# A change to a kernel

A Trainium2 kernel in Tile for eight cores. Each change is traced through the code before it is run; then its result is given, and at the end why.

## The inputs

From the reference program:

~~~python
kernel_name = 'mk_cond_seq_d2_seqx_r4_0ddc69'
~~~

The reference program's inputs, by name, type and shape, before any split over the cores:

~~~text
x: bfloat16 [4, 512, 256]
cond_1024: bfloat16 [4, 256]
L0_cond_ln1_w: bfloat16 [256]
L0_cond_ln1_b: bfloat16 [256]
L0_cond_ln2_w: bfloat16 [256]
L0_cond_ln2_b: bfloat16 [256]
L0_cond_wq: bfloat16 [256, 256]
L0_cond_bq: bfloat16 [256]
L0_cond_wk: bfloat16 [256, 256]
L0_cond_bk: bfloat16 [256]
L0_cond_wv: bfloat16 [256, 256]
L0_cond_bv: bfloat16 [256]
L0_cond_wo: bfloat16 [256, 256]
L0_cond_bo: bfloat16 [256]
L0_cond_wt_attn: bfloat16 [256, 512]
L0_cond_bt_attn: bfloat16 [512]
L0_cond_wt_ffn: bfloat16 [256, 512]
L0_cond_bt_ffn: bfloat16 [512]
L0_cond_w1: bfloat16 [256, 1024]
L0_cond_b1: bfloat16 [1024]
L0_cond_w2: bfloat16 [1024, 256]
L0_cond_b2: bfloat16 [256]
L1_cond_Wm: bfloat16 [256, 1536]
L1_cond_bm: bfloat16 [1536]
L1_cond_Lam_re: bfloat16 [64]
L1_cond_Lam_im: bfloat16 [64]
L1_cond_B_re: bfloat16 [64, 256]
L1_cond_B_im: bfloat16 [64, 256]
L1_cond_C_re: bfloat16 [256, 64]
L1_cond_C_im: bfloat16 [256, 64]
L1_cond_D_diag: bfloat16 [256]
L1_cond_log_step: bfloat16 [64]
L1_cond_Wc: bfloat16 [256, 512]
L1_cond_bc: bfloat16 [512]
L1_cond_W1: bfloat16 [256, 1024]
L1_cond_b1: bfloat16 [1024]
L1_cond_W2: bfloat16 [1024, 256]
L1_cond_b2: bfloat16 [256]
~~~

## The kernel

This version passes the check below.

~~~python
import contextlib
import ml_dtypes
import numpy as np
from concourse import bass, mybir
F32 = mybir.dt.float32
BF = mybir.dt.bfloat16
I32 = mybir.dt.int32
AF = mybir.ActivationFunctionType
ALU = mybir.AluOpType
AX = mybir.AxisListType
ENG = mybir.EngineType
EPS = 1e-5
MAGIC = 12582912.0
TWO_PI = float(2 * np.pi * (1 - 1e-6))
def input_shard_spec():
    return {
        "x": (("core_a", "core_b"), None, None),
        "cond_1024": (("core_a", "core_b"), None),
    }
def _consts():
    c = np.zeros((128, 450), np.float32)
    c[:, 0:128] = np.eye(128)
    for p in range(128):
        c[p, 128 + (p + 64) % 128] = 1.0
    c[0, 256:384] = 1.0
    for h in range(2):
        c[:, 384 + 32 * h:400 + 32 * h] = np.arange(1, 17)
        c[:, 400 + 32 * h:416 + 32 * h] = 16 * np.arange(16) + 256 * h
    c[0:64, 448] = 1.0
    c[64:, 448] = -1.0
    c[:, 449] = 1.0
    return c.astype(ml_dtypes.bfloat16)
def _selector():
    c = np.zeros((8, 2, 4, 128), np.float32)
    for r in range(8):
        c[r, r // 4, r % 4, :] = 1.0
    return c.reshape(8, 1024).astype(ml_dtypes.bfloat16)
def kernel(tc, ins, outs):
    nc = tc.nc
    out = outs[0]
    V, S, G, P = nc.vector, nc.scalar, nc.gpsimd, nc.tensor
    with contextlib.ExitStack() as es:
        sb = es.enter_context(tc.tile_pool(name="sb", bufs=1))
        wk2 = es.enter_context(tc.tile_pool(name="wk2", bufs=2))
        wk4 = es.enter_context(tc.tile_pool(name="wk4", bufs=4))
        PS = bass.MemoryType.PSUM
        pp = es.enter_context(tc.tile_pool(name="pp", bufs=1, space=PS))
        wkp9 = es.enter_context(tc.tile_pool(name="wkp9", bufs=9))
        es.enter_context(tc.manual_schedule())
        def T(name, shape, dtype=F32):
            return sb.tile(shape, dtype, name=name)
        def wview(key):
            return ins[key][:, :].rearrange("(t p) n -> p t n", p=128)
        def rview(key, lo=0, n=None):
            r = ins[key][:] if n is None else ins[key][lo:lo + n]
            return r.rearrange("(o n) -> o n", o=1)
        def chunks(key, lo=0, n=None):
            r = ins[key][:] if n is None else ins[key][lo:lo + n]
            return r.rearrange("(t p) -> t p", p=128)
        cst = T("cst", [128, 450], BF)
        ident = cst[:, 0:128]
        swp = cst[:, 128:256]
        e0 = cst[:, 256:384]
        sg = cst[:, 448:449]
        RC1 = T("RC1", [128, 128], BF)
        RC2 = T("RC2", [128, 128], BF)
        BP = T("BP", [128, 1280], BF)
        SEL = T("SEL", [128, 2, 512], BF)
        BC = T("BC", [128, 2, 128], BF)
        wqp = T("wqp", [128, 2, 16, 32], BF)
        wkp = T("wkp", [128, 2, 16, 32], BF)
        RC0 = T("RC0", [8, 128], BF)
        bS = [pp.tile([128, 512], F32, name=f"bS{i}") for i in range(3)]
        bT = [pp.tile([128, 512], F32, name=f"bT{i}") for i in range(4)]
        bA = pp.tile([128, 512], F32, name="bA")
        QM = T("QM", [128, 4, 2, 256], BF)
        Ms = T("Ms", [128, 8, 128], BF)
        Vau = T("Vau", [128, 4, 16, 17], BF)
        ones1 = T("ones1", [1, 1], BF)
        mhalf = T("mhalf", [128, 2])
        mone = T("mone", [128, 1])
        ebase = T("ebase", [128, 1])
        hsel = T("hsel", [128, 2])
        V.memset(wqp[:], 0.0)
        V.memset(ones1[:], 1.0)
        V.memset(RC1[:], 0.0)
        V.memset(RC1[32:36, :].rearrange("p (j d) -> p j d", d=32)[:, :, 16:17], 1.0)
        V.memset(mhalf[:], -0.5)
        V.memset(RC2[:], 0.0)
        V.memset(wkp[:], 0.0)
        V.memset(ebase[:], float(np.e))
        V.memset(mone[:], -1.0)
        V.memset(hsel[:, 0:1], 0.0)
        V.memset(hsel[:, 1:2], 1.0)
        V.memset(BC[:], 0.0)
        V.memset(BP[:], 0.0)
        x_sb = T("x_sb", [128, 4, 256], BF)
        cond_r = T("cond_r", [1, 256], BF)
        R3 = T("R3", [3, 64], BF)
        wta = T("wta", [128, 2, 512], BF)
        wk_s = T("wk_s", [128, 2, 256], BF)
        wq_s = T("wq_s", [128, 2, 256], BF)
        wv_s = T("wv_s", [128, 2, 256], BF)
        wo_s = T("wo_s", [128, 2, 256], BF)
        wtf = T("wtf", [128, 2, 512], BF)
        Wm_s = T("Wm_s", [128, 2, 1536], BF)
        Wc_s = T("Wc_s", [128, 2, 512], BF)
        w1_s = T("w1_s", [128, 2, 1024], BF)
        w2_s = T("w2_s", [128, 8, 256], BF)
        W1_s = T("W1_s", [128, 2, 1024], BF)
        W2_s = T("W2_s", [128, 8, 256], BF)
        Bst = T("Bst", [128, 256], BF)
        Cst = T("Cst", [128, 2, 3, 64], BF)
        B2_r = T("B2_r", [1, 256], BF)
        cdram = nc.inline_tensor(_consts(), name="cst_tab")
        sdram = nc.inline_tensor(_selector(), name="sel_tab")
        D = nc.sync.dma_start
        Dg = G.dma_start
        def padded(t):
            return t.rearrange("p (j d) -> p j d", d=32)[:, :, 0:16]
        D(out=x_sb[:], in_=ins["x"][0].rearrange("(t p) d -> p t d", p=128))
        S.dma_start(out=cond_r[:], in_=ins["cond_1024"][:, :])
        D(out=cst[:], in_=cdram[:, :])
        D(out=wta[:], in_=wview("L0_cond_wt_attn"))
        Dg(out=RC0[0:4, :], in_=chunks("L0_cond_bt_attn"))
        Dg(out=RC0[4:6, :], in_=chunks("L0_cond_ln1_w"))
        Dg(out=RC0[6:8, :], in_=chunks("L0_cond_ln1_b"))
        for i, key in enumerate(("L1_cond_log_step", "L1_cond_Lam_im", "L1_cond_Lam_re")):
            D(out=R3[i:i + 1, :], in_=rview(key))
        D(out=wk_s[:], in_=wview("L0_cond_wk"))
        D(out=wq_s[:], in_=wview("L0_cond_wq"))
        D(out=padded(RC1[0:4, :]), in_=ins["L0_cond_bq"][:].rearrange("(g j d) -> g j d", g=4, j=4))
        D(out=padded(RC1[32:36, :]), in_=ins["L0_cond_bk"][:].rearrange("(g j d) -> g j d", g=4, j=4))
        D(out=BP[0:1, 0:256], in_=rview("L0_cond_bv"))
        D(out=wv_s[:], in_=wview("L0_cond_wv"))
        D(out=wtf[:], in_=wview("L0_cond_wt_ffn"))
        D(out=Wm_s[:], in_=wview("L1_cond_Wm"))
        D(out=Wc_s[:], in_=wview("L1_cond_Wc"))
        D(out=RC2[18:20, :], in_=chunks("L0_cond_ln2_w"))
        D(out=RC2[20:22, :], in_=chunks("L0_cond_ln2_b"))
        D(out=RC2[22:24, :], in_=chunks("L1_cond_D_diag"))
        D(out=BP[0:1, 768:1024], in_=rview("L1_cond_bm", 1280, 256))
        D(out=W2_s[:], in_=wview("L1_cond_W2"))
        D(out=B2_r[:], in_=rview("L1_cond_b2"))
        D(out=Bst[0:64, :], in_=ins["L1_cond_B_re"][:, :])
        D(out=Bst[64:128, :], in_=ins["L1_cond_B_im"][:, :])
        D(out=Cst[:, :, 0, :], in_=wview("L1_cond_C_re"))
        D(out=Cst[:, :, 1, :], in_=wview("L1_cond_C_im"))
        D(out=wo_s[:], in_=wview("L0_cond_wo"))
        D(out=BP[0:1, 256:512], in_=rview("L0_cond_bo"))
        D(out=w1_s[:], in_=wview("L0_cond_w1"))
        D(out=w2_s[:], in_=wview("L0_cond_w2"))
        D(out=BP[0:1, 512:768], in_=rview("L0_cond_b2"))
        D(out=W1_s[:], in_=wview("L1_cond_W1"))
        D(out=BC[0:8, 1, :], in_=chunks("L1_cond_b1"))
        half_v = V.partition_id() & 1
        G.memset(Ms[:], 0.0)
        half_g = G.partition_id() & 1
        slot = V.partition_id() & 6
        hm = T("hm", [128, 1])
        rv = T("rv", [128, 8, 2])
        evs = [T(f"ev{q}", [128, 8, 256], BF) for q in range(2)]
        yo = [T(f"yo{q}", [128, 256], BF) for q in range(2)]
        cc = es.enter_context(tc.collective(replica_groups=[list(range(8))], shared_outs=[rv[:], evs[0][:], evs[1][:]], sems=3))
        def gts(o, a, s1, op0, s2=None, op1=None, eng=None):
            eng = eng or G
            if op1 is None:
                eng.tensor_scalar(out=o, in0=a, scalar1=s1, scalar2=None, op0=op0)
            else:
                eng.tensor_scalar(out=o, in0=a, scalar1=s1, scalar2=s2, op0=op0, op1=op1)
        def gtt(o, a, b, op, eng=None):
            (eng or G).tensor_tensor(out=o, in0=a, in1=b, op=op)
        mv1 = T("mv1", [128, 4, 2])
        rs1 = T("rs1", [128, 4])
        ve1 = T("ve1", [128, 4])
        xh = T("xh", [128, 4, 256], BF)
        tT = T("tT", [128, 2], BF)
        r0 = T("r0", [128, 8])
        r1 = T("r1", [128, 36])
        wz = wqp[:].rearrange("p a b c -> p (a b c)")
        def warmup(n):
            for _ in range(n):
                P.matmul(bS[2][:], wz[:, 0:128], wz[:, 0:512], start=True, stop=True)
        S.preload_act_table_set("trig_and_small")
        warmup(5)
        half_pe = P.partition_id() & 1
        for c in range(2):
            P.matmul(bA[:, c:c + 1], cond_r[0:1, c * 128:(c + 1) * 128], ones1[:], start=True, stop=True)
        S.copy(tT[:], bA[:, 0:2])
        warmup(2)
        for b in range(2):
            sts = []
            for t in (2 * b, 2 * b + 1):
                st = wk4.tile([128, 6], F32, name="st")
                V.bn_stats(out=st[:], in_=x_sb[:, t, :])
                sts.append(st)
            for t in (2 * b, 2 * b + 1):
                V.bn_aggr(out=mv1[:, t, :], in_=sts[t % 2][:])
            gts(ve1[:, 2 * b:2 * b + 2], mv1[:, 2 * b:2 * b + 2, 1], EPS, ALU.add, eng=V)
            gtt(rs1[:, 2 * b:2 * b + 2], ve1[:, 2 * b:2 * b + 2], mhalf[:, 0:2], ALU.pow)
        c1p = bT[0]
        for i in range(4):
            for k in range(2):
                P.matmul(c1p[:, i:i + 1], wta[:, k, i * 128:(i + 1) * 128], tT[:, k:k + 1], start=(k == 0), stop=(k == 1))
        P.matmul(bT[2][:, 0:8], RC0[:], cst[0:8, 0:8], start=True, stop=True)
        S.copy(r0[:], bT[2][:, 0:8])
        lam = T("lam", [128, 3])
        for o in (0, 64):
            P.matmul(bT[1][o:o + 64, 0:3], R3[:], cst[0:3, 0:3], start=True, stop=True)
        S.copy(lam[:], bT[1][:, 0:3])
        warmup(1)
        tTb = T("tTb", [128, 2, 128], BF)
        md1 = T("md1", [128, 4])
        m1 = T("m1", [128, 4])
        tmp1 = T("tmp1", [128, 2])
        bq4 = T("bq4", [128, 4])
        bkc = r1[:, 32:36]
        dtc = T("dtc", [128, 1])
        th = T("th", [128, 1])
        ph = T("ph", [128, 2, 32])
        phr = T("phr", [128, 2, 32])
        E = T("E", [128, 2, 32])
        cs1 = E[:, :, 0]
        lr, li = lam[:, 2:3], lam[:, 1:2]
        lrc = T("lrc", [128, 1])
        it1 = T("it1", [128, 256])
        gtt(dtc[:], ebase[:], lam[:, 0:1], ALU.pow)
        gts(th[:], li, dtc[:], ALU.mult, float(1.0 / (2 * np.pi)), ALU.mult)
        gts(ph[:, 1, :], cst[:, bass.ds(half_g * 32 + 384, 32)], th[:], ALU.mult)
        gts(ph[:, 0, :], ph[:, 1, :], 0.25, ALU.add)
        gts(phr[:], ph[:], MAGIC, ALU.add, MAGIC, ALU.subtract)
        gtt(ph[:], ph[:], phr[:], ALU.subtract)
        xnT = T("xnT", [128, 2, 512], BF)
        tps_ = [bS[b][:].rearrange("p (d q) -> p d q", d=2) for b in range(2)]
        def xhat(b):
            for t in (2 * b, 2 * b + 1):
                V.tensor_scalar(out=xh[:, t, :], in0=x_sb[:, t, :], scalar1=mv1[:, t, 0:1], scalar2=rs1[:, t:t + 1],
                                op0=ALU.subtract, op1=ALU.mult)
                for d in range(2):
                    P.matmul(tps_[b][:, d, (t % 2) * 128:(t % 2 + 1) * 128], xh[:, t, d * 128:(d + 1) * 128], ident, start=True, stop=True)
        def xn_ev(b):
            cs_ = slice(b * 256, b * 256 + 256)
            S.activation(xnT[:, 0, cs_], tps_[b][:, 0, :], AF.Identity, scale=m1[:, 0:1], bias=m1[:, 2:3])
            V.tensor_scalar(out=xnT[:, 1, cs_], in0=tps_[b][:, 1, :], scalar1=m1[:, 1:2], scalar2=m1[:, 3:4], op0=ALU.mult, op1=ALU.add)
        warmup(1)
        S.copy(wkp[:, :, :, 0:16], wk_s[:].rearrange("p t (h d) -> p t h d", d=16))
        V.tensor_tensor(out=md1[:], in0=c1p[:, 0:4], in1=r0[:, 0:4], op=ALU.add)
        V.scalar_tensor_tensor(out=m1[:, 0:2], in0=md1[:, 2:4], scalar=1.0, in1=r0[:, 4:6], op0=ALU.add, op1=ALU.mult)
        V.scalar_tensor_tensor(out=tmp1[:], in0=md1[:, 2:4], scalar=1.0, in1=r0[:, 6:8], op0=ALU.add, op1=ALU.mult)
        V.tensor_tensor(out=m1[:, 2:4], in0=tmp1[:], in1=md1[:, 0:2], op=ALU.add)
        xhat(0)
        P.matmul(bT[3][:, 0:36], RC1[:], cst[:, 0:36], start=True, stop=True)
        P.matmul(bS[2][:], ident, x_sb[:, 0:2, :].rearrange("p a b -> p (a b)"), start=True, stop=True)
        xhat(1)
        S.copy(wqp[:, :, :, 0:16], wq_s[:].rearrange("p t (h d) -> p t h d", d=16))
        xn_ev(0)
        S.copy(r1[:], bT[3][:, 0:36])
        gts(bq4[:], r1[:, 0:4], 0.25, ALU.mult)
        G.memset(Vau[:, :, :, 16:17], 1.0)
        xn_ev(1)
        for _ in range(2):
            P.matmul(bS[2][:], ident, x_sb[:, 0:2, :].rearrange("p a b -> p (a b)"), start=True, stop=True)
        G.memset(QM[:], 0.0)
        G.memset(SEL[:], 0.0)
        Dg(out=RC2[0:4, :], in_=chunks("L0_cond_bt_ffn"))
        Dg(out=RC2[4:14, :], in_=chunks("L1_cond_bm", 0, 1280))
        Dg(out=RC2[14:18, :], in_=chunks("L1_cond_bc"))
        D(out=SEL[0:8, :, :].rearrange("p a b -> p (a b)"), in_=sdram[:, :])
        D(out=BC[0:8, 0, :], in_=chunks("L0_cond_b1"))
        QT = T("QT", [128, 4, 256], BF)
        KA = T("KA", [128, 4, 512], BF)
        QA = T("QA", [128, 8, 128], BF)
        def kproj(g, bank):
            for k in range(2):
                P.matmul(bank[:], wkp[:, k, 4 * g:4 * g + 4, :].rearrange("p h d -> p (h d)"), xnT[:, k, :], start=(k == 0), stop=(k == 1))
        def qproj(g, bank):
            for k in range(2):
                P.matmul(bank[:, 0:256], wqp[:, k, 4 * g:4 * g + 4, :].rearrange("p h d -> p (h d)"),
                         xnT[:, k, bass.ds(half_pe * 256, 256)], start=(k == 0), stop=(k == 1))
        def k_ev(g, bank):
            S.activation(KA[:, g, :], bank[:], AF.Identity, bias=bkc[:, g:g + 1])
        def q_ev(g, bank):
            V.tensor_scalar(out=QT[:, g, :], in0=bank[:, 0:256], scalar1=0.25, scalar2=bq4[:, g:g + 1], op0=ALU.mult, op1=ALU.add)
        def q_mask(g):
            for i in range(2):
                p = slice(32 * (i + 1), 32 * (i + 2))
                G.tensor_copy(out=QM[p, g, i, :], in_=QT[p, g, :])
        def vproj(tt, bank):
            vp = bank[:].rearrange("p (i n) -> p i n", i=2)
            for i in range(2):
                t = 2 * tt + i
                P.matmul(vp[:, i, :], e0, BP[:, 0:256], start=True, stop=False)
                for k in range(2):
                    P.matmul(vp[:, i, :], xnT[:, k, t * 128:(t + 1) * 128], wv_s[:, k, :], start=False, stop=(k == 1))
        def v_ev(tt, bank):
            S.copy(Vau[:, 2 * tt:2 * tt + 2, :, 0:16], bank[:].rearrange("p (t h d) -> p t h d", t=2, d=16))
        def smm(u, j, full=False):
            if u > 7:
                return
            qt, g = u // 4, u % 4
            sbk = bS[(4 * u + j) % 3]
            if full:
                P.matmul(sbk[:], QM[:, g, j - 1, qt * 128:(qt + 1) * 128], KA[:, g, :], start=True, stop=True)
            else:
                p = slice(32 * j, 32 * j + 32)
                P.matmul(sbk[:], QT[p, g, qt * 128:(qt + 1) * 128], KA[p, g, :], start=True, stop=True)
        def smax(u, j):
            if u > 7:
                return
            V.tensor_reduce(out=Ms[:, u, 32 * j + 16:32 * j + 17], in_=bS[(4 * u + j) % 3][:], axis=AX.X, op=ALU.max, negate=True)
        def aug(u):
            qt, g = u // 4, u % 4
            qa = bT[1][:, 0:128]
            P.matmul(qa, ident, QT[:, g, qt * 128:(qt + 1) * 128], start=True, stop=False)
            P.matmul(qa, Ms[:, u, :], ident, start=False, stop=True)
            S.copy(QA[:, u, :], qa)
        def sc_mm(u, js):
            g = u % 4
            for k in range(4):
                for j in js:
                    p = slice(32 * j, 32 * j + 32)
                    P.matmul(bT[j][:, k * 128:(k + 1) * 128], KA[p, g, k * 128:(k + 1) * 128], QA[p, u, :], start=True, stop=True)
        def sc_exp(u, js):
            for j in js:
                PT = wkp9.tile([128, 4, 128], BF, name="PT")
                S.activation(PT[:], bT[j][:].rearrange("p (k q) -> p k q", k=4), AF.Exp)
                pts[(u, j)] = PT
        pts = {}
        A = bA[:, 0:272].rearrange("p (h d) -> p h d", d=17)
        def av(u, js):
            g = u % 4
            for j in js:
                h = 4 * g + j
                PT = pts.pop((u, j))
                for k in range(4):
                    P.matmul(A[:, h, :], PT[:, k, :], Vau[:, k, h, :], start=(k == 0), stop=(k == 3))
        def fill(n):
            for _ in range(n):
                P.matmul(bA[:, 320:512], ident, KA[:, 0, 0:192], start=True, stop=True)
        md = T("md", [128, 18])
        q1 = T("q1", [128, 18])
        m2 = T("m2", [128, 4])
        m4 = T("m4", [128, 4])
        diagG = T("diagG", [128, 2, 128], BF)
        diagD = T("diagD", [128, 2, 128], BF)
        CS = T("CS", [128, 2, 256])
        Crp = T("Crp", [128, 2, 256], BF)
        rc = T("rc", [128, 1])
        BT = T("BT", [128, 2, 256], BF)
        Wc1 = T("Wc1", [128, 256], BF)
        Wc2 = T("Wc2", [128, 256], BF)
        W2g = T("W2g", [128, 8, 256], BF)
        zl = T("zl", [128, 256])
        Pl = T("Pl", [128, 2, 256], BF)
        uT = T("uT", [128, 2, 256], BF)
        Y = [bS[2][:, 0:256], bS[1][:, 0:256]]
        def ln_a(Yt):
            st = wk4.tile([128, 6], F32, name="st")
            V.bn_stats(out=st[:], in_=Yt)
            mv = wk4.tile([128, 2], F32, name="mv")
            V.bn_aggr(out=mv[:], in_=st[:])
            ve = wk4.tile([128, 1], F32, name="ve")
            gts(ve[:], mv[:, 1:2], EPS, ALU.add, eng=V)
            rs = wk4.tile([128, 1], F32, name="rs")
            gtt(rs[:], ve[:], mhalf[:, 0:1], ALU.pow)
            return mv, rs
        def ln_b(Yt, mr):
            xa = wk2.tile([128, 256], BF, name="xa")
            V.tensor_scalar(out=xa[:], in0=Yt, scalar1=mr[0][:, 0:1], scalar2=mr[1][:], op0=ALU.subtract, op1=ALU.mult)
            return xa
        def tr_mm(xa, bank):
            tp = bank[:, 0:256].rearrange("p (d q) -> p d q", d=2)
            for d in range(2):
                P.matmul(tp[:, d, :], xa[:, d * 128:(d + 1) * 128], ident, start=True, stop=True)
            return tp
        def tr_ev(tp, dst, scale, bias, act):
            for d in range(2):
                if act and d == 1:
                    S.activation(dst[:, d, :], tp[:, d, :], AF.Identity, scale=scale[:, d:d + 1], bias=bias[:, d:d + 1])
                else:
                    V.tensor_scalar(out=dst[:, d, :], in0=tp[:, d, :], scalar1=scale[:, d:d + 1], scalar2=bias[:, d:d + 1],
                                    op0=ALU.mult, op1=ALU.add)
        def ffn_pre(lay, q, bank, warm=0):
            for i in range(warm):
                P.matmul(bank[:], ident, KA[:, 0, :], start=True, stop=True)
            P.matmul(bank[:], BC[:, lay, :], SEL[:, q, :], start=True, stop=True)
            return bank[:].rearrange("p (a b) -> p a b", a=4)
        def ffn_up(F, hn, w1, q):
            for i in range(4):
                f = 4 * q + i
                for k in range(2):
                    P.matmul(F[:, i, :], w1[:, k, f * 128:(f + 1) * 128], hn[:, k, :], start=False, stop=(k == 1), skip_group_check=True)
        def gelu(hT, F, q, func):
            S.activation(hT[:, q], F, func)
        def ffn_dn(hT, q, w2, bcol, Yt):
            if q == 0:
                P.matmul(Yt, e0, BP[:, bcol:bcol + 256], start=False, stop=False, skip_group_check=True)
            for i in range(4):
                f = 4 * q + i
                P.matmul(Yt, hT[:, q, i, :], w2[:, f, :], start=False, stop=(f == 7), skip_group_check=True)
        def y_init(qt):
            P.matmul(Y[qt], ident, x_sb[:, bass.ds(half_pe * 2 + qt, 1), :].rearrange("p a b -> p (a b)"), start=True, stop=False)
            P.matmul(Y[qt], e0, BP[:, 256:512], start=False, stop=False)
        def ot_ev(tp, qt):
            oT = wk2.tile([128, 2, 128], BF, name="oT")
            V.tensor_copy(out=oT[:], in_=tp)
            for k in range(2):
                P.matmul(Y[qt], oT[:, k, :], wo_s[:, k, :], start=False, stop=(k == 1))
        def s5_up(qt, bank):
            qs = slice(qt * 128, (qt + 1) * 128)
            up = bank[:, 0:256].rearrange("p (d q) -> p d q", d=2)
            for i in range(2):
                for k in range(2):
                    P.matmul(up[:, i, :], BT[:, k, i * 128:(i + 1) * 128], uT[:, k, qs], start=(k == 0), stop=(k == 1))
            return up
        def s5_rot(up, qt):
            qs = slice(qt * 128, (qt + 1) * 128)
            t12 = wk2.tile([128, 2, 128], F32, name="t12")
            V.tensor_tensor(out=t12[:], in0=up, in1=CS[:, :, qs], op=ALU.mult)
            return t12
        def s5_scan(t12, qt):
            qs = slice(qt * 128, (qt + 1) * 128)
            w = wk2.tile([128, 128], F32, name="w")
            V.tensor_tensor(out=w[:], in0=t12[:, 0, :], in1=t12[:, 1, :], op=ALU.add)
            V.tensor_tensor_scan(out=zl[:, qs], data0=rc[:].broadcast_to([128, 128]), data1=w[:],
                                 initial=(0.0 if qt == 0 else zl[:, 127:128]), op0=ALU.mult, op1=ALU.add)
        def s5_out(qt):
            qs = slice(qt * 128, (qt + 1) * 128)
            V.tensor_tensor(out=Pl[:, :, qs], in0=CS[:, :, qs],
                            in1=zl[:, qs].rearrange("p (o l) -> p o l", o=1).broadcast_to([128, 2, 128]), op=ALU.mult)
            Yt = Y[qt]
            for d in range(2):
                P.matmul(Yt[:, d * 128:(d + 1) * 128], uT[:, d, qs], diagD[:, d, :], start=False, stop=False, skip_group_check=True)
            P.matmul(Yt, Pl[:, 0, qs], Wc1[:], start=False, stop=False, skip_group_check=True)
            P.matmul(Yt, Pl[:, 1, qs], Wc2[:], start=False, stop=False, skip_group_check=True)
        def pre_exp():
            S.activation(rc[:], lrc[:], AF.Exp)
            rpow = T("rpow", [128, 256])
            S.activation(rpow[:], it1[:], AF.Exp, scale=lrc[:])
            return rpow
        cr = T("cr", [128, 42])
        c2r, r2 = cr[:, 0:18], cr[:, 18:42]
        def pre_cv(part):
            for n in range(part * 6, part * 6 + 6):
                W, c0 = (wtf, n * 128) if n < 4 else (Wm_s, (n - 4) * 128) if n < 14 else (Wc_s, (n - 14) * 128)
                for k in range(2):
                    P.matmul(bA[:, 272 + n:273 + n], W[:, k, c0:c0 + 128], tT[:, k:k + 1], start=(k == 0), stop=(k == 1))
        def pre_r2():
            P.matmul(bA[:, 290:314], RC2[:], cst[:, 0:24], start=True, stop=True)
            S.copy(cr[:], bA[:, 272:314])
        def pre_cols():
            gtt(md[:], c2r, r2[:, 0:18], ALU.add)
            gts(q1[:], md[:], 1.0, ALU.add)
            gtt(m2[:, 0:2], q1[:, 2:4], r2[:, 18:20], ALU.mult)
            m2t = T("m2t", [128, 2])
            gtt(m2t[:], q1[:, 2:4], r2[:, 20:22], ALU.mult)
            gtt(m2[:, 2:4], m2t[:], md[:, 0:2], ALU.add)
            gtt(m4[:, 0:2], q1[:, 14:16], q1[:, 12:14], ALU.mult)
            m4t = T("m4t", [128, 2])
            gtt(m4t[:], q1[:, 12:14], md[:, 16:18], ALU.mult)
            gtt(m4[:, 2:4], m4t[:], md[:, 10:12], ALU.add)
            gD = T("gD", [128, 2])
            gtt(gD[:], md[:, 8:10], r2[:, 22:24], ALU.mult)
            gD_ref.append(gD)
        gD_ref = []
        def pre_diag():
            for d in range(2):
                gts(diagG[:, d, :], ident, md[:, 8 + d:9 + d], ALU.mult)
                gts(diagD[:, d, :], ident, gD_ref[0][:, d:d + 1], ALU.mult)
        def pre_tables(rpow):
            Ea = E[:, :, 16:32].rearrange("p c (a o) -> p c a o", o=1)
            Eb = E[:, :, 0:16].rearrange("p c (o b) -> p c o b", o=1)
            def ab(ca, cb):
                return Ea[:, ca].broadcast_to([128, 16, 16]), Eb[:, cb].broadcast_to([128, 16, 16])
            tq = T("tq", [128, 4, 256])
            for i, (ca, cb) in enumerate(((0, 0), (1, 1), (1, 0), (0, 1))):
                a, b = ab(ca, cb)
                gtt(tq[:, i, :].rearrange("p (a b) -> p a b", a=16), a, b, ALU.mult)
            gtt(CS[:, 0, :], tq[:, 0, :], tq[:, 1, :], ALU.subtract)
            gtt(CS[:, 1, :], tq[:, 2, :], tq[:, 3, :], ALU.add)
            rph = T("rph", [128, 256])
            gts(rph[:], rpow[:], hm[:], ALU.mult)
            for i in range(2):
                gtt(Crp[:, i, :], CS[:, i, :], rph[:], ALU.mult)
        def pre_B():
            nr = T("nr", [128, 2])
            gts(nr[:, 0:1], cs1[:, 0:1], rc[:], ALU.mult, -1.0, ALU.add)
            gts(nr[:, 1:2], cs1[:, 1:2], rc[:], ALU.mult)
            den = T("den", [128, 4])
            gtt(den[:, 0:1], lr, lr, ALU.mult)
            gtt(den[:, 1:2], li, li, ALU.mult)
            gtt(den[:, 2:3], den[:, 0:1], den[:, 1:2], ALU.add)
            rden = T("rden", [128, 1])
            gtt(rden[:], den[:, 2:3], mone[:], ALU.pow)
            gg = T("gg", [128, 6])
            gtt(gg[:, 0:1], nr[:, 0:1], lr, ALU.mult)
            gtt(gg[:, 1:2], nr[:, 1:2], li, ALU.mult)
            gtt(gg[:, 0:1], gg[:, 0:1], gg[:, 1:2], ALU.add)
            gtt(gg[:, 2:3], nr[:, 1:2], lr, ALU.mult)
            gtt(gg[:, 3:4], nr[:, 0:1], li, ALU.mult)
            gtt(gg[:, 2:3], gg[:, 2:3], gg[:, 3:4], ALU.subtract)
            gre = T("gre", [128, 1])
            gim = T("gim", [128, 1])
            gtt(gre[:], gg[:, 0:1], rden[:], ALU.mult)
            gtt(gim[:], gg[:, 2:3], rden[:], ALU.mult)
            sgim = T("sgim", [128, 1])
            gtt(sgim[:], gim[:], sg, ALU.mult)
            ngre = T("ngre", [128, 1])
            gts(ngre[:], gre[:], sg, ALU.mult, -1.0, ALU.mult)
            Gb = T("Gb", [128, 256], BF)
            gt1 = T("gt1", [128, 4, 128])
            gts(gt1[:, 0, :], swp, sgim[:], ALU.mult)
            gts(gt1[:, 1, :], swp, ngre[:], ALU.mult)
            gts(gt1[:, 2, :], ident, gre[:], ALU.mult)
            gts(gt1[:, 3, :], ident, gim[:], ALU.mult)
            gtt(Gb[:].rearrange("p (a b) -> p a b", a=2), gt1[:, 0:2, :], gt1[:, 2:4, :], ALU.add)
            Gb_ref.append(Gb)
        Gb_ref = []
        def pre_B2():
            bp = bS[1][:].rearrange("p (d n) -> p d n", d=2)
            for d in range(2):
                P.matmul(bp[:, d, :], Bst[:, d * 128:(d + 1) * 128], Gb_ref[0][:], start=True, stop=True)
            V.tensor_copy(out=BT[:], in_=bp)
        def pre_C():
            sg2 = T("sg2", [128, 1])
            G.tensor_copy(out=Cst[:, :, 2, :], in_=Cst[:, :, 0, :])
            gts(sg2[:], sg, 2.0, ALU.mult)
            return sg2
        def pre_C2(sg2):
            wp = bS[1][:].rearrange("p (d n) -> p d n", d=2)
            for i in range(2):
                for d in range(2):
                    P.matmul(wp[:, i, d * 128:(d + 1) * 128], Cst[:, d, i:i + 2, :].rearrange("p a b -> p (a b)"), diagG[:, d, :], start=True, stop=True)
            V.tensor_scalar(out=Wc1[:], in0=wp[:, 0, :], scalar1=sg2[:], scalar2=None, op0=ALU.mult)
            V.tensor_scalar(out=Wc2[:], in0=wp[:, 1, :], scalar1=-2.0, scalar2=None, op0=ALU.mult)
        def pre_gf():
            gfp = bS[1]
            P.matmul(gfp[:, 0:256], e0, BP[:, 768:1024], start=True, stop=False)
            for k in range(2):
                P.matmul(gfp[:, 0:256], tTb[:, k, :], Wm_s[:, k, 1280:1536], start=False, stop=(k == 1))
            gf = T("gf", [128, 256], BF)
            V.tensor_copy(out=gf[:], in_=gfp[:, 0:256])
            return gf
        def pre_W2(gf):
            for f in range(8):
                gtt(W2g[:, f, :], W2_s[:, f, :], gf[:], ALU.mult)
            gtt(BP[0:1, 1024:1280], B2_r[:], gf[0:1, :], ALU.mult)
        kproj(0, bT[0])
        k_ev(0, bT[0])
        qproj(0, bT[1])
        q_ev(0, bT[1])
        kproj(1, bT[2])
        qproj(1, bT[3])
        for j in range(3):
            smm(0, j)
        q_ev(1, bT[3])
        k_ev(1, bT[2])
        S.activation(E[:], ph[:], AF.Sin, scale=TWO_PI)
        S.preload_act_table_set("exp_and_others")
        smax(0, 0)
        vproj(0, bT[0])
        smm(0, 3)
        kproj(2, bA)
        qproj(2, bT[3])
        smax(0, 1)
        smm(1, 0)
        k_ev(2, bA)
        vproj(1, bT[2])
        smax(0, 2)
        smm(1, 1)
        v_ev(0, bT[0])
        smax(0, 3)
        gtt(lrc[:], lr, dtc[:], ALU.mult)
        G.tensor_copy(out=tTb[:], in_=tT[:].rearrange("p (k o) -> p k o", o=1).broadcast_to([128, 2, 128]))
        for g in range(2):
            q_mask(g)
        G.iota(it1[:], pattern=[[1, 256]], base=1, channel_multiplier=0, allow_small_or_imprecise_dtypes=True)
        Asb = T("Asb", [128, 16, 17])
        rec0 = T("rec0", [128, 16])
        on0 = T("on0", [128, 16, 16], BF)
        for u in range(8):
            fu = u >= 1
            aug(u)
            if u > 0:
                sc_exp(u - 1, (3,))
            smm(u + 1, 2, fu)
            if u == 5:
                S.copy(Asb[:], A)
            elif u > 1:
                av(u - 1, (0, 1, 2))
            if u == 0:
                v_ev(1, bT[2])
            if u == 1:
                qproj(3, bA)
            smax(u + 1, 0)
            if u == 0:
                q_ev(2, bT[3])
                q_mask(2)
                kproj(3, bA)
            if u == 1:
                q_ev(3, bA)
                q_mask(3)
                V.tensor_copy(out=hm[:], in_=hsel[:, bass.ds(half_v, 1)])
            smm(u + 1, 3)
            sc_mm(u, (0, 1))
            smax(u + 1, 1)
            smm(u + 2, 0)
            sc_exp(u, (0, 1))
            sc_mm(u, (2, 3))
            if u == 5:
                V.reciprocal(out=rec0[:], in_=Asb[:, :, 16])
                gtt(on0[:], Asb[:, :, 0:16], rec0[:].rearrange("p (h o) -> p h o", o=1).broadcast_to([128, 16, 16]), ALU.mult)
                av(4, (0, 1, 2))
            if u == 1:
                av(0, (0, 1, 2))
            smax(u + 1, 2)
            smm(u + 2, 1, fu)
            if u == 0:
                k_ev(3, bA)
            else:
                av(u - 1, (3,))
            smax(u + 1, 3)
            sc_exp(u, (2,))
            if u in (1, 2, 3):
                pre_cv(u - 1)
            if 1 <= u < 7:
                fill(2)
            if u == 2:
                rpow = pre_exp()
                pre_tables(rpow)
                pre_B()
            if u == 3:
                pre_r2()
                pre_cols()
                pre_diag()
                sg2 = pre_C()
            if u == 6:
                y_init(0)
                ot0 = tr_mm(on0[:].rearrange("p h d -> p (h d)"), bS[0])
        sc_exp(7, (3,))
        gf = pre_gf()
        ot_ev(ot0, 0)
        mr = ln_a(Y[0])
        pre_W2(gf)
        pre_B2()
        x0 = ln_b(Y[0], mr)
        S.preload_act_table_set("gelu_and_others")
        hn0 = wk2.tile([128, 2, 128], BF, name="hn")
        tp = tr_mm(x0, bS[0])
        tr_ev(tp, hn0, m2[:, 0:2], m2[:, 2:4], False)
        av(7, (0, 1, 2, 3))
        rec1 = T("rec1", [128, 16])
        on1 = T("on1", [128, 16, 16], BF)
        V.reciprocal(out=rec1[:], in_=A[:, :, 16])
        V.tensor_tensor(out=on1[:], in0=A[:, :, 0:16], in1=rec1[:].rearrange("p (h o) -> p h o", o=1).broadcast_to([128, 16, 16]), op=ALU.mult)
        F0 = [ffn_pre(0, 0, bT[0]), None]
        ffn_up(F0[0], hn0, w1_s, 0)
        hT0 = wk2.tile([128, 2, 4, 128], BF, name="hT")
        gelu(hT0, F0[0], 0, AF.Gelu)
        pre_C2(sg2)
        y_init(1)
        ot1 = tr_mm(on1[:].rearrange("p h d -> p (h d)"), bA)
        F0[1] = ffn_pre(0, 1, bT[1])
        ffn_up(F0[1], hn0, w1_s, 1)
        gelu(hT0, F0[1], 1, AF.Gelu)
        ot_ev(ot1, 1)
        mr1 = ln_a(Y[1])
        ffn_dn(hT0, 0, w2_s, 512, Y[0])
        ffn_dn(hT0, 1, w2_s, 512, Y[0])
        x1 = ln_b(Y[1], mr1)
        F1 = [ffn_pre(0, q, bT[2 + q], 2 * q) for q in range(2)]
        hn1 = wk2.tile([128, 2, 128], BF, name="hn")
        tp = tr_mm(x1, bA)
        tr_ev(tp, hn1, m2[:, 0:2], m2[:, 2:4], True)
        mr0 = ln_a(Y[0])
        hT1 = wk2.tile([128, 2, 4, 128], BF, name="hT")
        for q in range(2):
            ffn_up(F1[q], hn1, w1_s, q)
            gelu(hT1, F1[q], q, AF.Gelu)
        xb0 = ln_b(Y[0], mr0)
        tp = tr_mm(xb0, bS[0])
        tr_ev(tp, uT[:, :, 0:128], q1[:, 6:8], md[:, 4:6], False)
        up0 = s5_up(0, bT[0])
        ffn_dn(hT1, 0, w2_s, 512, Y[1])
        ffn_dn(hT1, 1, w2_s, 512, Y[1])
        t12 = s5_rot(up0, 0)
        mr1 = ln_a(Y[1])
        s5_scan(t12, 0)
        xb1 = ln_b(Y[1], mr1)
        tp = tr_mm(xb1, bA)
        tr_ev(tp, uT[:, :, 128:256], q1[:, 6:8], md[:, 4:6], True)
        S.preload_act_table_set("gelu_apprx_tanh_and_others")
        up1 = s5_up(1, bT[1])
        t12 = s5_rot(up1, 1)
        s5_scan(t12, 1)
        zin = T("zin", [128, 1])
        Pc = T("Pc", [128, 2, 256], BF)
        cc.remote_dma_broadcast_einops(rv[:], zl[:, 254:256], remote_sem=cc.sems[0], repeat="R p f -> S p R f")
        for qt in range(2):
            s5_out(qt)
        cc.wait_inc(cc.sems[0], 16, acquire=[rv[:]])
        V.tensor_copy(out=zin[:], in_=rv[:, bass.ds(slot, 1), 1:2].rearrange("p a b -> p (a b)"))
        for qt in range(2):
            qs = slice(qt * 128, (qt + 1) * 128)
            V.tensor_scalar(out=Pc[:, :, qs], in0=Crp[:, :, qs], scalar1=zin[:], scalar2=None, op0=ALU.mult)
        mrs = []
        for qt in range(2):
            qs = slice(qt * 128, (qt + 1) * 128)
            P.matmul(Y[qt], Pc[:, 0, qs], Wc1[:], start=False, stop=False, skip_group_check=True)
            P.matmul(Y[qt], Pc[:, 1, qs], Wc2[:], start=False, stop=True, skip_group_check=True)
            mrs.append(ln_a(Y[qt]))
        F = [[None, None], [None, None]]
        hT = [wk2.tile([128, 2, 4, 128], BF, name="hT") for _ in range(2)]
        F[0] = [ffn_pre(1, q, bT[q], 2) for q in range(2)]
        hns, xcs = [], []
        for qt in range(2):
            xcs.append(ln_b(Y[qt], mrs[qt]))
            hns.append(wk2.tile([128, 2, 128], BF, name="hn"))
        tp = tr_mm(xcs[0], bS[0])
        tr_ev(tp, hns[0], m4[:, 0:2], m4[:, 2:4], True)
        ffn_up(F[0][0], hns[0], W1_s, 0)
        tp = tr_mm(xcs[1], bA)
        tr_ev(tp, hns[1], m4[:, 0:2], m4[:, 2:4], True)
        gelu(hT[0], F[0][0], 0, AF.Gelu_apprx_tanh)
        ffn_up(F[0][1], hns[0], W1_s, 1)
        gelu(hT[0], F[0][1], 1, AF.Gelu_apprx_tanh)
        F[1][0] = ffn_pre(1, 0, bT[2])
        ffn_up(F[1][0], hns[1], W1_s, 0)
        gelu(hT[1], F[1][0], 0, AF.Gelu_apprx_tanh)
        F[1][1] = ffn_pre(1, 1, bT[3])
        ffn_dn(hT[0], 0, W2g, 1024, Y[0])
        ffn_dn(hT[0], 1, W2g, 1024, Y[0])
        ffn_up(F[1][1], hns[1], W1_s, 1)
        gelu(hT[1], F[1][1], 1, AF.Gelu_apprx_tanh)
        ffn_dn(hT[1], 0, W2g, 1024, Y[1])
        ffn_dn(hT[1], 1, W2g, 1024, Y[1])
        of = out[:, :, :].rearrange("b l d -> (b l) d").rearrange("(r t p) d -> p t r d", r=8, t=2)
        for qt in range(2):
            V.tensor_copy(out=yo[qt][:], in_=Y[qt])
            cc.remote_dma_broadcast_einops(evs[qt][:], yo[qt][:], remote_sem=cc.sems[1 + qt], repeat="R p f -> S p R f")
        for qt in range(2):
            cc.wait_inc(cc.sems[1 + qt], 16, acquire=[evs[qt][:]])
            nc.sync.dma_start(out=of[:, qt, :, :], in_=evs[qt][:])
~~~

## The check

Each version is built for the chip and then run in the instruction-level simulator with its race detector on. The run must end, and the outputs must be finite and agree with the reference within bounds. A version can fail by a data race, a semaphore race, a deadlock, NaN or inf, wrong values, a read of memory that it has not written, or a refusal by the build. The simulator fills memory that was never written with NaN and refuses most reads of bytes that still belong to an earlier tile. Tile gives a tile its slot at its first write; tiles of one tag take their slots in the order in which the code first writes them, while other ready work may be reordered; a deadlock over slots is found when the kernel is built.

## Change 1, to the kernel above

~~~diff
--- before.py
+++ after.py
@@ -601,6 +601,8 @@
                 q_ev(3, bA)
                 q_mask(3)
                 V.tensor_copy(out=hm[:], in_=hsel[:, bass.ds(half_v, 1)])
+            if 2 <= u < 7:
+                fill(2)
             smm(u + 1, 3)
             sc_mm(u, (0, 1))
             smax(u + 1, 1)
@@ -623,8 +625,8 @@
             sc_exp(u, (2,))
             if u in (1, 2, 3):
                 pre_cv(u - 1)
-            if 1 <= u < 7:
-                fill(2)
+            if u < 7:
+                fill(3 if u > 3 else 2)
             if u == 2:
                 rpow = pre_exp()
                 pre_tables(rpow)
~~~

### Trace

1. The diff, hunk by hunk.
   - Hunk 1 inserts `if 2 <= u < 7: fill(2)` before `smm(u + 1, 3)`. It adds TensorE writes to `bA[:, 320:512]` that read `ident` and `KA[:, 0, 0:192]`.
   - Hunk 2 replaces `if 1 <= u < 7: fill(2)` with `if u < 7: fill(3 if u > 3 else 2)`. This adds a fill at u = 0 and one extra matmul at u = 4, 5 and 6.
   - No tile, tag, semaphore or shape is added.

2. Operand check. `P.matmul(bA[:, 320:512], ident, KA[:, 0, 0:192], start=True, stop=True)` has bf16 operands in SBUF and a 192-column fp32 output. It starts at byte 1280 and ends at byte 2048 of one bank, so it is legal.
   `ident` comes from `D(out=cst[:]...)`. `KA[:, 0, :]` comes from `k_ev(0, bT[0])`, issued before the loop. Even the new u = 0 fill reads written bytes.

3. Do the new columns overwrite live data in `bA`? `A` occupies 0:272, `pre_cv` writes 272 to 289, and `pre_r2` writes 290:314. Columns 320:512 are disjoint from all three.
   The full-bank users are `kproj(2, bA)` and `kproj(3, bA)`, so u = 0 needs separate care.

4. Trip u = 0. Order on the page: `kproj(3, bA)` writes 0:512, then `smm(1, 3)`, the score matmuls, `k_ev(3, bA)`, `smax(1, 3)`, `sc_exp(0, (2,))`, and now `fill(2)`.
   Could the fill overwrite columns 320:512 before `k_ev(3)` copies them to `KA[:, 3, :]`? The read is issued earlier and covers those same columns. Tile therefore records a WAR dependency, and the fill waits for ScalarE. `k_ev(3)` needs only the earlier `kproj(3)`, so that wait ends. At u = 1 `qproj(3, bA)` writes 0:256 with its own start flag, and `q_ev(3, bA)` reads only those columns. Closed.

5. Does a fill's start flag break an open accumulation? The Trainium skill's PSUM page says the first matmul's flag clears written-bits over the whole 2 KiB bank on the quadrants written, while data stays. With 128 output partitions, every quadrant of `bA` is cleared.
   - Hunk 1, u = 2: `av(1, (0, 1, 2))` has just run. Each head runs k = 0 to 3 contiguously, with `stop=(k == 3)`, so no group is open.
   - u = 5: the `av(4, ...)` call comes after the fill, and its k = 0 starts afresh.
   - u = 6: `av(5, (0, 1, 2))` is complete before the fill; `y_init(0)` opens a group in `bS[2]`, not `bA`.
   - Hunk 2: the nearest predecessors are `av(u - 1, (3,))` and, for u = 1 to 3, `pre_cv(u - 1)`, whose two-matmul groups also close. At u = 0 `kproj(3)` ended with k = 1.
   
   Finished sums keep their data, and no later matmul accumulates onto them. Closed.

6. Bank collisions. At u = 5 `S.copy(Asb[:], A)` reads columns 0:272 on ScalarE, and the new fill soon writes 320:512 on TensorE. The PSUM page warns that disjoint columns of one bank and quadrant still collide.
   `bA` is one tile, and Tile's bank tracker serializes a same-bank pair from two engines within a tensor, so the fill waits on the copy. The same covers `S.copy(cr[:], bA[:, 272:314])` at u = 3, followed by PE work at u = 4. At u = 1 hunk 1 is off while `q_ev(3, bA)` reads; the later `av(0, ...)` is the next PE write. The widened fill at u = 4 precedes the u = 5 copy, which waits on it likewise. Two PE writes share a full-height tile position and complete in program order.

7. Could the new waits form a cycle? At u = 5 the fill waits on `S.copy(Asb)`. In ScalarE order that copy sits behind `sc_exp(4, (3,))`, which needs `sc_mm(4, (2, 3))`, issued on PE in trip 4. The copy also needs `av(3, (3,))` and the u = 4 fills, all earlier on PE. Every edge points backward.
   PT slots: the order of `sc_exp` and `av` is untouched, so the nine-slot tag turns over in the same sequence. No cycle appears.

8. After the loop, `av(7, ...)` restarts its groups, and `rec1` and `on1` read only 0:272. `tr_mm(..., bA)` writes 0:256 afresh. Nothing reads fill columns 320:512 as data.

9. Weighing. The added matmuls write scratch columns only. The riskiest new access is the u = 0 fill over `kproj(3)` output; it is closed by `k_ev(3, bA)` standing before it with overlapping columns. The second is the u = 5 fill beside the `Asb` copy, closed by bank-level tracking on the single tile `bA`. No fault was found, so the forecast is a pass.

Verdict before the run: it passes the check (chance of passing: 95 in 100).

### Result

The version passed the check.

## Why change 1 passed

A near version produced NaN or inf:

~~~text
concourse.bass_interp.WorkerFailure: Worker process crashed during simulation: 1 (exit code 1), 2 (exit code 1), 3 (exit code 1), 4 (exit code 1), 5 (exit code 1), 6 (exit code 1), 7 (exit code 1), 8 (exit code 1)
Worker 1 raised bass_rust.NonfiniteError: rec0_396 has 32 nonfinite elements, 0.09765625%
(The other workers' errors are in this exception's `raised`, and on stderr.)
~~~

From that version to this one:

~~~diff
--- before.py
+++ after.py
@@ -602,5 +602,5 @@
                 q_mask(3)
                 V.tensor_copy(out=hm[:], in_=hsel[:, bass.ds(half_v, 1)])
-            if 2 <= u < 7 or u == 0:
+            if 2 <= u < 7:
                 fill(2)
             smm(u + 1, 3)
~~~

The place easiest to break is trip u = 0. `kproj(3, bA)` fills all 512 columns of `bA`, and only `k_ev(3, bA)`, later in that trip, copies them into `KA[:, 3, :]`. A fill between the two would replace columns 320:512. Here `if 2 <= u < 7:` keeps the early fill out of trip 0, and the new late fill stands after `k_ev(3, bA)`, so it must wait for that read.

The near version differs only by `or u == 0`, which puts `fill(2)` exactly between them. Columns 320:512 then hold group 0's keys, bias included, and `k_ev` adds group 3's bias. Row 16 of each 32-row block, normally 1 through `RC1`, becomes 2 there. `QA` carries the negated maximum in that row, so those 192 keys get it subtracted twice, while `smax` measured scores with no such term.

The message gives 32 nonfinite elements, 0.09765625%, in `rec0_396`, the reciprocal of the softmax sums in `Asb[:, :, 16]`. That share means 32,768 elements, while `rec0` has 128 × 16 = 2,048, so the count fits its broadcast to [128, 16, 16] in the `on0` product: two reciprocals, each read 16 times. Likely those two sums underflowed to zero, which also needs the scores of the other 320 keys to lie far below the maximum; the message does not print them.

The deciding rule comes from the code: a write to the same columns placed between a producer and its reader is ordered, yet the reader then gets the wrong data.

The trace in hindsight. The forecast was right. Step 4 decided it: it named the overlap of the fill with `kproj(3, bA)` and closed it by `k_ev(3, bA)` being issued earlier, which is the very order that the near version breaks. Steps 3 and 5 hold on recount: `pre_cv` ends at column 289, and no group in `bA` is open at any fill. No step's conclusion is false. Step 4's "needs only the earlier `kproj(3)`" is loose: `k_ev(3, bA)` also reads `bkc` and stands behind `sc_exp(0, (0, 1))` on ScalarE, but all of that depends only on work issued before the fill, so the wait still ends. The pass settles in the simulator the doubts of steps 6 and 7 about bank access and a cycle of waits; it settles nothing about the chip.

To carry over. When a filler matmul is added or moved in a bank that other steps borrow, check for each trip that it does not stand between a borrower's write and the read that evacuates it where their columns overlap; dependency tracking orders such an overwrite but does not prevent it.
